# Graph attention over typed edges followed by two-expert feed-forward per node

A Trainium2 kernel in raw Bass, and a series of changes to it. Each change is traced through the code, then its result is given.

The kernel runs in stages over 30 node tiles: `node_stage` builds features and right logits, `edge_stage` does segment softmax attention, `route_stage` picks two experts per node, and `expert_stage` and `combine_stage` apply and sum them. The edge stage walks 498 pairs in 32 groups (30 of 16 pairs, then 10 and 8), with `meta`, `gath` and `hot` double-buffered by group parity. Within a period the Pool engine gathers rows, the scalar engine makes one-hot matrices and exponentials, the tensor engine transposes and sums, and the vector engine scans for maxima, scales and accumulates into `acc`. The expert stage walks 37 slot tiles of 256 rows with rows and weights double-buffered by tile parity. Explicit semaphore counts order the engines, and `Chain` orders dependent vector instructions through a running count on `v_step`.

## The inputs

The reference program's inputs, by name, type and shape:

~~~text
x: float32 [3750, 256]
src: int32 [120000]
dst: int32 [120000]
edge_type_8: int32 [120000]
L0_gnn_conv_weights: float32 [8, 4, 256, 64]
L0_gnn_attn_l: float32 [8, 4, 64]
L0_gnn_attn_r: float32 [8, 4, 64]
L0_gnn_h_bias: float32 [256]
L0_ffn_Wr: float32 [256, 8]
L0_ffn_br: float32 [8]
L0_ffn_ln_g: float32 [8, 256]
L0_ffn_ln_b: float32 [8, 256]
L0_ffn_W1: float32 [8, 256, 1024]
L0_ffn_b1: float32 [8, 1024]
L0_ffn_W2: float32 [8, 1024, 256]
L0_ffn_b2: float32 [8, 256]
~~~

## The kernel

This version passes the check below. Parts that the changes do not touch are left out, as marked.

~~~python
from contextlib import ExitStack
import numpy as np
import concourse.bass as bass
import concourse.mybir as mybir
F32 = mybir.dt.float32
I32 = mybir.dt.int32
U32 = mybir.dt.uint32
ALU = mybir.AluOpType
ACT = mybir.ActivationFunctionType
AX = mybir.AxisListType
P = 128
N_NODES = 3750
N_EDGES = 120000
D = 256
HEADS = 4
HD = D // HEADS
RELS = 8
EXPERTS = 8
HID = 1024
TILES = -(-N_NODES // P)
ROWS = TILES * P
KD = D // P
KH = HID // P
FW = D + HEADS
UNIT = 128
BLK = 2
EBLOCKS = -(-N_EDGES // (BLK * UNIT))
CHUNK_ROWS = (EBLOCKS + 1) * BLK
PAIRS = EBLOCKS + TILES - 1
GB = 16
GU = GB * BLK
assert GU * HEADS == P
SIZES = [GB] * ((PAIRS - 18) // GB) + [10, 8]
GROUPS = len(SIZES)
BASES = [sum(SIZES[:g]) for g in range(GROUPS)]
assert sum(SIZES) == PAIRS and all(n % 2 == 0 and 0 < n <= GB for n in SIZES)
QUAD = 4
BIG = 1.0e38
EPS = 1e-5
SLOPE = 0.2
LBP = 67
LBJ = EBLOCKS // LBP
assert LBP * LBJ == EBLOCKS
SLOT_TILE = 256
SLOT_TILES = (2 * ROWS + EXPERTS * (SLOT_TILE - 1)) // SLOT_TILE
SLOTS = SLOT_TILES * SLOT_TILE
# ... lines 47 to 52 left out
C_W = C_SLOT + SLOT_TILES
# ... lines 54 to 76 left out
class Chain:
    def __init__(self, eng, sem):
        self.eng, self.sem, self.base, self.n = eng, sem, 0, 0
    def start(self, base):
        self.base, self.n = base, 0
    def __call__(self, ins):
        ins.then_inc(self.sem, 1)
        self.n += 1
        self.eng.wait_ge(self.sem, self.base + self.n)
def wait_apart(pool, sem, value, carrier):
    pool.wait_ge(sem, value)
    pool.sem_inc(carrier, 1)
# ... lines 89 to 96 left out
def node_stage(nc, sb, x, conv, conv_t, attn, edges, numbers_dram, feats, slots_x, cst_dram):
    with ExitStack() as ctx:
        def t(name, shape, dt=F32):
            return ctx.enter_context(nc.sbuf_tensor(name, shape, dt))
        def sem(name):
            return ctx.enter_context(nc.semaphore(name))
        W = D + 2 * HEADS
        BUFS = 3
        BATCHES = ((0, 6), (6, 18), (18, TILES))
# ... lines 106 to 128 left out
        psF = ctx.enter_context(nc.psum_tensor("psF", [P, BUFS, 2, 512], F32))
        psT = ctx.enter_context(nc.psum_tensor("psT", [P, 512], F32))
        psW = ctx.enter_context(nc.psum_tensor("psW", [P, 512], F32))
# ... lines 132 to 155 left out
        def evacuate(eng, copy, mine, done, i):
# ... lines 157 to 159 left out
            for n in range(4 * i, 4 * i + 4):
# ... lines 161 to 165 left out
                copy(er_sb[:, i].rearrange("p (h r) -> p r h", r=RELS)[:, 2 * pair:2 * pair + 2],
                     psF[:, n % BUFS, :, FW:W]).then_inc(done, 1)
        with nc.Block() as block:
            @block.sync
            def _(sp):
# ... lines 171 to 183 left out
                for i in range(TILES):
# ... lines 185 to 189 left out
                    if i == 2:
                        sp.wait_ge(acc_zero, 1)
                        sp.dma_start(slots_x.rearrange("(k p) f -> p k f", p=P),
                                     acc[:, 0:1, 0:D].to_broadcast([P, SLOTS // P, D])).then_inc(slots_zero, 16)
                for q in range(2):
                    sp.wait_ge(row_stored[q], 16 * (TILES // 2))
                sp.wait_ge(slots_zero, 16)
            @block.gpsimd
            def _(pool):
                pool.memset(acc[:], 0.0).then_inc(acc_zero, 1)
            @block.vector
            def _(dve):
# ... lines 202 to 214 left out
                def normalise(i):
                    if i >= 2:
                        dve.wait_ge(xT_ready, i - 1)
                    dve.tensor_scalar(xh[:, i % 2], xs[:, i], mean[:, i:i + 1], rstd[:, i:i + 1],
                                      ALU.subtract, ALU.mult).then_inc(xh_ready, 1)
# ... lines 220 to 226 left out
                def pass_pairs():
                    dve.wait_ge(counted, 1)
                    step(dve.tensor_tensor(stair[:], psW[0:steps, 0:1], cst[0:steps, C_NUMBER:C_NUMBER + 1], ALU.add))
                    dve.tensor_scalar(passed[:], numbers[:], stair[:], None, ALU.is_gt).then_inc(passed_ready, 1)
                def place_pairs():
                    dve.wait_ge(placed, 1)
# ... lines 233 to 273 left out
            def _(act):
                def deviation(b):
                    lo, hi = BATCHES[b]
                    act.wait_ge(var_ready, b + 1)
                    act.activation(std[:, lo:hi], std[:, lo:hi], ACT.Sqrt, bias=eps[:]).then_inc(std_ready, 1)
                deviation(0)
                deviation(1)
                for i in range(TILES):
                    act.wait_ge(xT_ready, i + 1)
                    act.copy(xT[:, i % 2].rearrange("p k c -> p (k c)"), psT[:, 0:D]).then_inc(xT_copied, 1)
                    if i == 1:
                        deviation(2)
                    evacuate(act, act.copy, on_act, copied_act, i)
            @block.tensor
            def _(pe):
                def turn(i):
                    pe.wait_ge(xh_ready, i + 1)
                    if i >= 1:
                        pe.wait_ge(xT_copied, i)
                    for k in range(KD):
                        ins = pe.transpose(psT[:, k * P:(k + 1) * P], xh[:, i % 2, k * P:(k + 1) * P], ident)
                    ins.then_inc(xT_ready, 1)
                pe.wait_ge(attn_ready, 1)
                pe.wait_ge(wt_in, 16 * KD)
# ... lines 298 to 330 left out
def edge_stage(nc, sb, edges, feats):
    with ExitStack() as ctx:
        def t(name, shape, dt=F32):
            return ctx.enter_context(nc.sbuf_tensor(name, shape, dt))
        def psum(name, shape):
            return ctx.enter_context(nc.psum_tensor(name, shape, F32))
        def sem(name):
            return ctx.enter_context(nc.semaphore(name))
# ... lines 339 to 370 left out
        BANKS = 3
# ... lines 372 to 376 left out
        S_ET, S_LV, S_YZ, S_PHI, S_DT = 0, 128, 288, 352, 356
        SLOTS_Q = GU // QUAD
        LAG = 3
        PQ = QUAD // BLK
# ... lines 381 to 390 left out
        edge_rows = edges.rearrange("t h c e -> (t h) (c e)")
        def quads(g):
            if not isinstance(g, int):
                return SLOTS_Q
            return SIZES[g] // PQ if 0 <= g < GROUPS else 0
        def pairs_before(g):
            return BASES[g] if isinstance(g, int) else g * GB
        def quads_before(g):
            return BASES[g] // PQ if isinstance(g, int) else g * SLOTS_Q
        def landed(g, q):
            if isinstance(g, int):
                return 16 * BLK * sum(SIZES[q:g + 1:2])
            return 8 * BLK * GB * g + 16 * BLK * GB - 8 * BLK * GB * q
        def each_period(eng, body, first, last_loop):
            for g in range(first):
                body(g, g % 2)
            loops = (last_loop + 1 - first) // 2
            with eng.Fori(0, loops) as i:
                for k in range(2):
                    body(i * 2 + (first + k), (first + k) % 2)
            for g in range(first + 2 * loops, GROUPS):
                body(g, g % 2)
        def there(g):
            return not isinstance(g, int) or 0 <= g < GROUPS
        LAST_LOOP = GROUPS - 4
        with nc.Block() as block:
            @block.sync
            def _(sp):
                def load_meta(g, q):
                    for b in range(GB):
                        r = sp.value_load(pair_row[0:1, bass.ds(g, 1), b], min_val=0, max_val=(CHUNK_ROWS - BLK) * HEADS)
                        sp.dma_start(meta[b * BLK * HEADS:(b + 1) * BLK * HEADS, q],
                                     edge_rows[bass.ds(r, BLK * HEADS), :]).then_inc(meta_in[q], 16)
                load_meta(0, 0)
                load_meta(1, 1)
                def period(g, q):
                    if there(g + 2):
                        sp.wait_ge(rows_ready, g + 1)
                        load_meta(g + 2, q)
                each_period(sp, period, 1, LAST_LOOP)
            @block.gpsimd
            def _(pool):
                def gather_features(g, q, reuse=True):
                    wait_apart(pool, idx_ready, g + 1, carrier)
                    for j in range(quads(g)):
                        if reuse:
                            wait_apart(pool, sum_ready, pairs_before(g - 2) + PQ * j + PQ, carrier)
                        for u in range(j * QUAD, (j + 1) * QUAD):
                            pool.indirect_dma_start(gath[:, q, u], None, feats,
                                                    bass.IndirectOffsetOnAxis(ap=idxT[:, q, u:u + 1], axis=0)).then_inc(gath_in[q], 16)
                each_period(pool, lambda g, q: gather_features(g, q, not isinstance(g, int) or g >= 2), 2, GROUPS - 3)
            @block.vector
            def _(dve):
                step = Chain(dve, v_step)
                def meta_rows(g, q):
                    dve.wait_ge(meta_in[q], 8 * GB * g + 16 * GB - 8 * GB * q)
                    dst, src, typ = (meta[:, q, k * UNIT:(k + 1) * UNIT] for k in range(3))
                    dve.scalar_tensor_tensor(rows[:, 0], src, float(RELS), typ, ALU.mult, ALU.add)
                    dve.tensor_copy(rows[:, 2], typ)
                    dve.tensor_scalar(rows[:, 1], dst, sb["tile_off"][:, bass.ds(g, 1)], None, ALU.add).then_inc(rows_ready, 1)
                    dve.wait_ge(rows_ready, g + 1)
                    dve.tensor_scalar(cat[:, q, 2:4], rows[:, 1, 0:UNIT:UNIT - 1], 64.0, sb["tile_of"][:, bass.ds(g, 1)],
                                      ALU.mult, ALU.add)
                    dve.tensor_copy(cat[:, q, 4:5], rows[:, 1, 0:1])
                    dve.memset(reset[:, q, 0:UNIT + 1:UNIT], 0.0)
                    step(dve.tensor_tensor(reset[:, q, 1:UNIT], rows[:, 1, 1:UNIT], rows[:, 1, 0:UNIT - 1], ALU.not_equal))
                    dve.tensor_scalar(reset[:, q, 1:UNIT], reset[:, q, 1:UNIT], -BIG, None, ALU.mult)
                def meta_columns(g, q):
                    dve.wait_ge(rowsT_ready, g + 1)
                    step(dve.tensor_tensor(typeT[:, q], psS[:, 2 * P:3 * P:HEADS].unsqueeze(2).to_broadcast([P, GU, RELS]),
                                           iota8.unsqueeze(1).to_broadcast([P, GU, RELS]), ALU.is_equal))
                    dve.tensor_copy(idxT[:, q], psS[:, 0:P:HEADS])
                    dve.tensor_scalar(ndlT[:, q], psS[:, P:2 * P:HEADS], -1.0, None, ALU.mult).then_inc(idx_ready, 1)
                def pick_right(g, q):
                    dve.wait_ge(er_done, quads_before(g) + quads(g))
                    all4 = er_all[:].rearrange("p (u h r) -> p u h r", u=GU, r=RELS)
                    step(dve.tensor_tensor(all4, psE[:].rearrange("p b (u h r) -> p (b u) h r", r=RELS, h=HEADS),
                                           typeT[:, q].unsqueeze(2).to_broadcast([P, GU, HEADS, RELS]), ALU.mult))
                    step(dve.tensor_reduce(er_e[:], all4, AX.X, ALU.add))
                def logits(g, q):
                    dve.wait_ge(gath_in[q], landed(g, q))
                    e0 = e_sb[:, 0].rearrange("p (u h) -> p u h", h=HEADS)
                    step(dve.tensor_tensor(e0, gath[:, q, :, D:FW], er_e[:], ALU.add))
                    dve.scalar_tensor_tensor(e_sb[:, 1], e_sb[:, 0], SLOPE, e_sb[:, 0], ALU.mult, ALU.max).then_inc(e_ready, 1)
                def chunk_maxima(g, q):
                    fwd, bwd = reset[:, q, 0:UNIT], reset[:, q, UNIT:0:-1]
                    dve.wait_ge(eT_ready, g + 1)
                    step(dve.tensor_tensor_scan(seg[:, 0], fwd, psS[:, S_ET:S_ET + UNIT], -BIG, ALU.add, ALU.max))
                    step(dve.tensor_tensor_scan(seg[:, 1, ::-1], bwd, seg[:, 0, ::-1], -BIG, ALU.add, ALU.max))
                    step(dve.tensor_copy(cat[:, q, 0:2], seg[:, 1, 0:UNIT:UNIT - 1]))
                    dve.tensor_tensor(spread[:], cat[:, q].unsqueeze(2).to_broadcast([P, 5, GU]),
                                      masku.unsqueeze(1).to_broadcast([P, 5, GU]), ALU.mult).then_inc(spread_ready, 1)
                def chain_maxima(g, q):
                    lf, ll, kf, kl, fp = (psS[0:HEADS, S_LV + k * GU:S_LV + (k + 1) * GU] for k in range(5))
                    k_last, r_last = lv[:, 0], lv[:, 1]
                    go_on, no_go, single, both, m_first, tail = (lv[:, k] for k in range(2, 8))
                    used = SIZES[g] * BLK if isinstance(g, int) else GU
                    dve.wait_ge(lv_ready, g + 1)
                    step(dve.tensor_copy(k_last[:, 1:GU + 1], kl))
                    dve.tensor_scalar(first_hot[:], iota[0:HEADS, :], fp[:, 0:1], None, ALU.is_equal)
                    step(dve.tensor_tensor(go_on[:, 0:GU], kf, k_last[:, 0:GU], ALU.is_equal))
                    dve.tensor_tensor(single[:, 0:GU], kf, k_last[:, 1:GU + 1], ALU.is_equal)
# ... lines 493 to 503 left out
                    step(dve.tensor_tensor(yz[:, 0], yz[:, 0], m_first[:, 0:GU], ALU.max))
                    step(dve.tensor_tensor(phi_log[:], r_last[:, 0:1], yz[:, 0, 0:1], ALU.subtract))
                    step(dve.tensor_tensor(phi_log[:], phi_log[:], go_on[:, 0:1], ALU.mult))
                    dve.tensor_scalar(phi_diag[:], ident[0:HEADS, 0:HEADS], phi_log[:], None, ALU.mult).then_inc(yz_ready, 1)
                    dve.tensor_copy(k_last[:, 0:1], k_last[:, used:used + 1])
                    step(dve.tensor_copy(r_last[:, 0:1], r_last[:, used:used + 1]))
                def shifts(g, q):
                    fwd, bwd = reset[:, q, 0:UNIT], reset[:, q, UNIT:0:-1]
                    dve.wait_ge(yzT_ready, g + 1)
                    step(dve.tensor_tensor(yz_all[:], psS[:, S_YZ:S_YZ + 2 * GU].rearrange("p (y u) -> p y u", y=2),
                                           masku.unsqueeze(1).to_broadcast([P, 2, GU]), ALU.mult))
                    step(dve.tensor_reduce(yz_col[:], yz_all[:], AX.X, ALU.add))
                    step(dve.tensor_tensor_scan(seg[:, 0], fwd, seg[:, 1], yz_col[:, 0:1], ALU.add, ALU.max))
                    step(dve.tensor_tensor_scan(seg[:, 1, ::-1], bwd, seg[:, 0, ::-1], yz_col[:, 1:2], ALU.add, ALU.max))
                    dve.tensor_tensor(dn[:], psS[:, S_ET:S_ET + UNIT], seg[:, 1], ALU.subtract).then_inc(dn_ready, 1)
                def tile_acc(g, b):
                    d = dve.value_load(pair_tile[0:1, bass.ds(g, 1), b], min_val=0, max_val=TILES - 1)
                    return acc[:, bass.ds(d, 1), :].rearrange("p a w -> p (a w)")
                def scale(g, q, j):
                    if j >= quads(g):
                        return
                    feat = gath[:, q, j * QUAD:(j + 1) * QUAD, 0:D].rearrange("p u (h d) -> p u h d", h=HEADS)
                    alpha = psA[:, j * QUAD * HEADS:(j + 1) * QUAD * HEADS].rearrange("p (u h) -> p u h", h=HEADS)
                    dve.tensor_tensor(feat, feat, alpha.unsqueeze(3).to_broadcast([P, QUAD, HEADS, HD]),
                                      ALU.mult).then_inc(scaled, 1)
                def add(g, j):
                    if j >= quads(g):
                        return
                    for b in range(PQ * j, PQ * j + PQ):
                        into = tile_acc(g, b)
                        dve.wait_ge(sum_ready, pairs_before(g) + b + 1)
                        dve.tensor_tensor(into, into, psP[:, b % BANKS, 0:FW], ALU.add).then_inc(sum_used, 1)
                        dve.wait_ge(sum_used, pairs_before(g) + b + 1)
                def carry_over(g):
                    into = tile_acc(g, 0)
                    dve.tensor_tensor(into[:, D:FW], into[:, D:FW], phi[:], ALU.mult)
                    feat = into[:, 0:D].rearrange("p (h d) -> p h d", h=HEADS)
                    step(dve.tensor_tensor(feat, feat, phi[:].unsqueeze(2).to_broadcast([P, HEADS, HD]), ALU.mult))
                dve.memset(lv[:, 0, 0:1], -1.0)
                step(dve.memset(lv[:, 1, 0:1], -BIG))
                step(dve.memset(lv[:, 5, GU:GU + 1], 0.0))
                meta_rows(0, 0)
                meta_columns(0, 0)
                meta_rows(1, 1)
                meta_columns(1, 1)
                pick_right(0, 0)
                STEPS = 29
                prologue = []
                def period(g, q):
                    if not isinstance(g, int) or g == LAST_LOOP + 1:
                        if not prologue:
                            prologue.append(step.base + step.n)
                        step.start(prologue[0] + (g - 1) * STEPS)
                    before = g - 1
                    logits(g, q)
                    add(before, 2)
                    scale(before, 1 - q, 4)
                    chunk_maxima(g, q)
                    add(before, 3)
                    scale(before, 1 - q, 5)
                    chain_maxima(g, q)
                    add(before, 4)
                    scale(before, 1 - q, 6)
                    scale(before, 1 - q, 7)
                    shifts(g, q)
                    add(before, 5)
                    add(before, 6)
                    dve.wait_ge(exp_ready, g + 1)
                    scale(g, q, 0)
                    if there(g + 2):
                        meta_rows(g + 2, q)
                    add(before, 7)
                    carry_over(g)
                    scale(g, q, 1)
                    if there(g + 2):
                        meta_columns(g + 2, q)
                    add(g, 0)
                    scale(g, q, 2)
                    add(g, 1)
                    scale(g, q, 3)
                    if there(g + 1):
                        pick_right(g + 1, 1 - q)
                    assert isinstance(g, int) or step.n == STEPS, step.n
                each_period(dve, period, 1, LAST_LOOP)
                last, q = GROUPS - 1, (GROUPS - 1) % 2
                for j in range(2, SLOTS_Q):
                    add(last, j)
                    scale(last, q, j + 2)
            @block.scalar
            def _(act):
                def one_hot(g, q, j):
                    if j >= quads(g):
                        return
                    if j == 0:
                        act.wait_ge(idx_ready, g + 1)
                    if not isinstance(g, int) or g >= 2:
                        act.wait_ge(sum_ready, pairs_before(g - 2) + PQ * j + PQ)
                    for k in range(QUAD):
                        u = j * QUAD + k
                        ins = act.activation(square[:, j % 2, k], iota, ACT.Square, bias=ndlT[:, q, u:u + 1])
                    ins.then_inc(squared, 1)
                    act.wait_ge(squared, quads_before(g) + j + 1)
                    act.activation(hot[:, q, j * QUAD:(j + 1) * QUAD], square[:, j % 2], ACT.Relu, bias=1.0,
                                   scale=-1.0).then_inc(hot_ready, 1)
                def copy(g, j):
                    if j >= quads(g):
                        return
                    act.wait_ge(hotT_ready, quads_before(g) + j + 1)
                    act.copy(hotT[:, j % 2], psOT[:]).then_inc(hotT_copied, 1)
                def both(g, q, js):
                    for j in js:
                        one_hot(g, q, j)
                        if j:
                            copy(g, j - 1)
                both(0, 0, range(SLOTS_Q))
                copy(0, SLOTS_Q - 1)
                def period(g, q):
                    both(g + 1, 1 - q, range(5))
                    act.wait_ge(dnT_ready, g + 1)
                    act.activation(phi[:], psS[:, S_PHI:S_PHI + HEADS], ACT.Exp)
                    act.activation(psA[:, 0:P], psS[:, S_DT:S_DT + P], ACT.Exp)
                    act.activation(gath[:, q, :, D:FW], psS[:, S_DT:S_DT + P].rearrange("p (u h) -> p u h", h=HEADS),
                                   ACT.Exp).then_inc(exp_ready, 1)
                    both(g + 1, 1 - q, range(5, SLOTS_Q))
                    copy(g + 1, SLOTS_Q - 1)
                each_period(act, period, 1, LAST_LOOP)
            @block.tensor
            def _(pe):
                def meta_rows(g):
                    pe.wait_ge(rows_ready, g + 1)
                    for k in range(3):
                        ins = pe.transpose(psS[:, k * P:(k + 1) * P], rows[:, k], ident)
                    ins.then_inc(rowsT_ready, 1)
                def turn(g, q, j):
                    if j >= quads(g):
                        return
                    pe.wait_ge(hot_ready, quads_before(g) + j + 1)
                    if j or not isinstance(g, int) or g > 0:
                        pe.wait_ge(hotT_copied, quads_before(g) + j)
                    for k in range(QUAD):
                        ins = pe.transpose(psOT[:, k * P:(k + 1) * P], hot[:, q, j * QUAD + k], ident)
                    ins.then_inc(hotT_ready, 1)
                def right_logits(g, j):
                    if not 0 <= j < quads(g):
                        return
                    W = RELS * HEADS
                    tables = []
                    for b in range(PQ * j, PQ * j + PQ):
                        d = pe.value_load(pair_tile[0:1, bass.ds(g, 1), b], min_val=0, max_val=TILES - 1)
                        tables.append(er_sb[:, bass.ds(d, 1), :].rearrange("p a c -> p (a c)"))
                    pe.wait_ge(hotT_copied, quads_before(g) + j + 1)
                    for k in range(QUAD):
                        u = j * QUAD + k
                        ins = pe.matmul(psE[:, u * W // 512, u * W % 512:u * W % 512 + W], hotT[:, j % 2, k * P:(k + 1) * P],
                                        tables[k // BLK], start=True, stop=True)
                    ins.then_inc(er_done, 1)
                def total(g, q, j):
                    if j >= quads(g):
                        return
                    pe.wait_ge(scaled, quads_before(g) + j + 1)
                    for b in range(PQ * j, PQ * j + PQ):
                        if b >= BANKS:
                            pe.wait_ge(sum_used, pairs_before(g) + b - BANKS + 1)
                        elif not isinstance(g, int) or g > 0:
                            pe.wait_ge(sum_used, pairs_before(g))
                        for u in range(b * BLK, (b + 1) * BLK):
                            ins = pe.matmul(psP[:, b % BANKS, 0:FW], hot[:, q, u], gath[:, q, u],
                                            start=u % BLK == 0, stop=u % BLK == BLK - 1)
                        ins.then_inc(sum_ready, 1)
                meta_rows(0)
                meta_rows(1)
                for j in range(SLOTS_Q):
                    turn(0, 0, j)
                    right_logits(0, j - 1)
                right_logits(0, SLOTS_Q - 1)
                def period(g, q):
                    def slot(s):
                        turn(g + 1, 1 - q, s)
                        if s == 0:
                            pe.wait_ge(e_ready, g + 1)
                            pe.transpose(psS[:, S_ET:S_ET + P], e_sb[:, 1], ident).then_inc(eT_ready, 1)
                        right_logits(g + 1, s - 1)
                        if s == 5 and there(g + 2):
                            meta_rows(g + 2)
                        if s < SLOTS_Q - LAG:
                            total(g - 1, 1 - q, s + LAG)
                        else:
                            total(g, q, s - (SLOTS_Q - LAG))
                    slot(0)
                    slot(1)
                    pe.wait_ge(spread_ready, g + 1)
                    pe.matmul(psS[0:HEADS, S_LV:S_LV + 5 * GU], selh, spread[:].rearrange("p k u -> p (k u)"),
                              start=True, stop=True).then_inc(lv_ready, 1)
                    slot(2)
                    pe.wait_ge(yz_ready, g + 1)
                    pe.matmul(psS[:, S_PHI:S_PHI + HEADS], first_hot[:], phi_diag[:], start=True, stop=True)
                    pe.matmul(psS[:, S_YZ:S_YZ + 2 * GU], selht, yz[:].rearrange("p y u -> p (y u)"),
                              start=True, stop=True).then_inc(yzT_ready, 1)
                    slot(3)
                    pe.wait_ge(dn_ready, g + 1)
                    pe.transpose(psS[:, S_DT:S_DT + P], dn[:], ident).then_inc(dnT_ready, 1)
                    for s in range(4, SLOTS_Q):
                        slot(s)
                    right_logits(g + 1, SLOTS_Q - 1)
                each_period(pe, period, 1, LAST_LOOP)
                for j in range(LAG, SLOTS_Q):
                    total(GROUPS - 1, (GROUPS - 1) % 2, j)
def route_stage(nc, sb, bias, wr, br, slots_x):
    with ExitStack() as ctx:
        def t(name, shape, dt=F32):
            return ctx.enter_context(nc.sbuf_tensor(name, shape, dt))
        def sem(name):
            return ctx.enter_context(nc.semaphore(name))
        TE = TILES * EXPERTS
        cst, acc, xs, slot_i, weight = sb["cst"], sb["acc"], sb["xs"], sb["slot_i"], sb["weight"]
        ident = cst[:, C_ID:C_ID + P]
        bias_all = t("bias_all", [P, D])
        wr_sb = t("wr_sb", [P, KD, EXPERTS])
        br_all = t("br_all", [P, EXPERTS])
# ... lines 723 to 751 left out
        psT = ctx.enter_context(nc.psum_tensor("psT_r", [P, 2, 512], F32))
        psL = ctx.enter_context(nc.psum_tensor("psL", [P, 512], F32))
        psC = ctx.enter_context(nc.psum_tensor("psC_r", [P, 2, 512], F32))
# ... lines 755 to 765 left out
        with nc.Block() as block:
            @block.sync
            def _(sp):
                sp.dma_start(bias_all[:], bias.to_broadcast([P, D])).then_inc(small_in, 16)
                sp.dma_start(wr_sb[:], wr.rearrange("(k p) e -> p k e", p=P)).then_inc(small_in, 16)
                sp.dma_start(br_all[:], br.to_broadcast([P, EXPERTS])).then_inc(small_in, 16)
            @block.scalar
            def _(act):
                act.wait_ge(var_ready, 1)
                act.activation(std[:], std[:], ACT.Sqrt, bias=eps[:]).then_inc(std_ready, 1)
                with act.Fori(0, TILES // 2) as i:
                    for q in range(2):
                        act.wait_ge(xtT_ready, i * 2 + q + 1)
                        act.copy(xtT[:, q].rearrange("p k c -> p (k c)"), psT[:, q, 0:D]).then_inc(xtT_copied, 1)
                act.wait_ge(var_ready, 2)
                act.activation(std[:], std[:], ACT.Sqrt, bias=eps[:]).then_inc(std_ready, 1)
                act.wait_ge(shifted, 1)
                act.activation(prob[:], prob[:], ACT.Exp).then_inc(exped, 1)
            @block.tensor
            def _(pe):
                pe.wait_ge(small_in, 48)
                for i in range(TILES):
                    pe.wait_ge(xt_ready, i + 1)
                    if i >= 2:
                        pe.wait_ge(xtT_copied, i - 1)
                    for k in range(KD):
                        ins = pe.transpose(psT[:, i % 2, k * P:(k + 1) * P], xt[:, i, k * P:(k + 1) * P], ident)
                    ins.then_inc(xtT_ready, 1)
                    for j in ([i - 1] if i >= 1 else []) + ([i] if i == TILES - 1 else []):
                        pe.wait_ge(xtT_copied, j + 1)
                        for k in range(KD):
                            ins = pe.matmul(psL[:, j * EXPERTS:(j + 1) * EXPERTS], xtT[:, j % 2, k], wr_sb[:, k],
                                            start=k == 0, stop=k == KD - 1)
                ins.then_inc(logits_ready, 1)
                pe.wait_ge(mask_ready, 1)
                counts = mask[:].rearrange("p e t -> p (e t)")
                pe.matmul(psC[:, 0, 0:TE], cst[:, C_TRI:C_TRI + P], counts, start=True, stop=True)
                pe.matmul(psC[:, 1, 0:TE], ones[:], counts, start=True, stop=True).then_inc(counted, 1)
            @block.vector
            def _(dve):
# ... lines 806 to 880 left out
                step(dve.tensor_copy(sb["expert_of"][:], owner[:]))
                def to_send(at, q):
                    dve.tensor_copy(slot_col[:, q], slot_i[:, :, bass.ds(at, 1)].rearrange("p k a -> p (k a)"))
                    dve.tensor_scalar(xn[:, q], tile(xt, at), mean[:, bass.ds(at, 1)], rstd[:, bass.ds(at, 1)],
# ... lines 885 to 892 left out
            def _(pool):
                with pool.Fori(0, TILES // 2) as i:
                    for q in range(2):
                        wait_apart(pool, xn_ready, i * 2 + q + 1, carrier)
                        for k in range(2):
                            pool.indirect_dma_start(slots_x, bass.IndirectOffsetOnAxis(ap=slot_col[:, q, k:k + 1], axis=0),
                                                    xn[:, q], None).then_inc(scattered[q], 16)
                for q in range(2):
                    pool.wait_ge(scattered[q], 32 * (TILES // 2))
def expert_stage(nc, sb, experts1, experts2, b2, slots_x, slots_y):
    with ExitStack() as ctx:
        def t(name, shape, dt=F32):
            return ctx.enter_context(nc.sbuf_tensor(name, shape, dt))
        def sem(name):
            return ctx.enter_context(nc.semaphore(name))
        HALVES = SLOT_TILE // P
        MG = 512 // SLOT_TILE
        GROUPS_H = KH // MG
        BANKS = 4
        N = SLOT_TILES
# ... lines 913 to 920 left out
        psX = ctx.enter_context(nc.psum_tensor("psX", [P, 2, 512], F32))
        psH = ctx.enter_context(nc.psum_tensor("psH", [P, BANKS, 512], F32))
        psY = ctx.enter_context(nc.psum_tensor("psY", [P, 2, 512], F32))
# ... lines 924 to 930 left out
        H_CREDIT = BANKS * MG
        Y_CREDIT = 2 * HALVES
# ... lines 933 to 936 left out
        def bank(q, g):
            return (q * GROUPS_H + g) % BANKS
        def each_tile(eng, body):
            loops = (N - 2) // 2
# ... lines 941 to 945 left out
        with nc.Block() as block:
            @block.sync
            def _(sp):
                def expert(s):
                    return sp.value_load(sb["expert_of"][0:1, bass.ds(s, 1)], min_val=0, max_val=EXPERTS - 1)
                def load_rows(s, q):
                    sp.dma_start(xrow[:, q], slots_x[bass.ds(s * SLOT_TILE, SLOT_TILE), :].rearrange(
                        "(j p) f -> p j f", p=P)).then_inc(x_in[q], 16)
                def load_first(e, q):
                    sp.dma_start(w1buf[:, q], experts1[bass.ds(e * P, P), :]).then_inc(w1_in[q], 16)
                def load_second(e, q):
                    sp.dma_start(w2buf[:, q], experts2[bass.ds(e * P, P), :]).then_inc(w2_in[q], 16)
                    sp.dma_start(b2_all[:, q], b2[bass.ds(e, 1), :].to_broadcast([P, D])).then_inc(w2_in[q], 16)
                load_rows(0, 0)
                e0 = expert(0)
                load_first(e0, 0)
                load_rows(1, 1)
                e1 = expert(1)
                load_first(e1, 1)
                load_second(e0, 0)
                load_second(e1, 1)
                def body(s, q, has_next, has_after):
                    if has_after:
                        sp.wait_ge(xT_ready, s + 1)
                        load_rows(s + 2, q)
                        e = expert(s + 2)
                        sp.wait_ge(h_used, s * KH + KH + H_CREDIT)
                        load_first(e, q)
                    sp.wait_ge(y_copied, s * HALVES + HALVES + Y_CREDIT)
                    if has_after:
                        load_second(e, q)
                    sp.dma_start(slots_y[bass.ds(s * SLOT_TILE, SLOT_TILE), :].rearrange("(j p) f -> p j f", p=P),
                                 yrow[:, q]).then_inc(y_stored[q], 16)
                each_tile(sp, body)
                sp.wait_ge(y_stored[0], 16 + 16 * ((N + 1) // 2))
                sp.wait_ge(y_stored[1], 16 + 16 * (N // 2))
            @block.tensor
            def _(pe):
                def turn(s, q, first=False):
                    pe.wait_ge(x_in[q], (s - q) * 8 + 16)
                    if not first:
                        pe.wait_ge(xe_ready, s - 1)
                    for k in range(KD):
                        for j in range(HALVES):
                            ins = pe.transpose(psX[:, q, k * SLOT_TILE + j * P:k * SLOT_TILE + (j + 1) * P],
                                               xrow[:, q, j, k * P:(k + 1) * P], ident)
                    ins.then_inc(xT_ready, 1)
                def first_layer(s, q):
                    pe.wait_ge(xe_ready, s + 1)
# ... lines 995 to 1015 left out
                def body(s, q, has_next, has_after):
                    if has_next:
                        first_layer(s + 1, 1 - q)
                    if has_after:
                        turn(s + 2, q)
                    second_layer(s, q)
                each_tile(pe, body)
            @block.scalar
            def _(act):
                act.sem_inc(h_used, H_CREDIT)
                def body(s, q, has_next, has_after):
                    act.wait_ge(y_copied, s * HALVES - HALVES + Y_CREDIT)
                    for m in range(KH):
                        if m % MG == 0:
                            act.wait_ge(h_ready, s * GROUPS_H + m // MG + 1)
                        act.activation(hT[:, q, m], psH[:, bank(q, m // MG), (m % MG) * SLOT_TILE:(m % MG + 1) * SLOT_TILE],
                                       ACT.Gelu, bias=w1buf[:, q, E1_B1 + m:E1_B1 + m + 1]).then_inc(h_used, 1)
                each_tile(act, body)
            @block.vector
            def _(dve):
                dve.sem_inc(y_copied, Y_CREDIT)
                dve.sem_inc(y_stored[0], 16)
                dve.sem_inc(y_stored[1], 16)
                def affine(s, q, first=False):
                    dve.wait_ge(xT_ready, s + 1)
                    dve.wait_ge(w1_in[q], (s - q) * 8 + 16)
                    if not first:
                        dve.wait_ge(h_ready, s * GROUPS_H - GROUPS_H)
                    for k in range(KD):
                        ins = dve.tensor_scalar(xeT[:, q, k], psX[:, q, k * SLOT_TILE:(k + 1) * SLOT_TILE],
                                                w1buf[:, q, E1_G + k:E1_G + k + 1], w1buf[:, q, E1_B + k:E1_B + k + 1],
                                                ALU.mult, ALU.add)
                    ins.then_inc(xe_ready, 1)
                affine(0, 0, first=True)
                affine(1, 1, first=True)
                def body(s, q, has_next, has_after):
                    if has_after:
                        affine(s + 2, q)
                    dve.wait_ge(w2_in[q], (s - q) * 16 + 32)
                    dve.wait_ge(y_stored[q], (s - q) * 8 + 16)
                    for j in range(HALVES):
                        dve.wait_ge(y_ready, s * HALVES + j + 1)
                        dve.tensor_tensor(yrow[:, q, j], psY[:, j, 0:D], b2_all[:, q], ALU.add).then_inc(y_copied, 1)
                each_tile(dve, body)
def combine_stage(nc, sb, slots_y, out):
    with ExitStack() as ctx:
        xs, weight = sb["xs"], sb["weight"]
        slot_col = ctx.enter_context(nc.sbuf_tensor("slot_col_c", [P, 4, 2], I32))
        ys = ctx.enter_context(nc.sbuf_tensor("ys", [P, 4, 2, D], F32))
        copied = ctx.enter_context(nc.semaphore("slots_copied"))
        landed = [ctx.enter_context(nc.semaphore(f"y_landed{q}")) for q in range(4)]
        carrier = ctx.enter_context(nc.semaphore("carrier_c"))
        half = ctx.enter_context(nc.semaphore("half_summed"))
        summed = ctx.enter_context(nc.semaphore("summed"))
        stored = ctx.enter_context(nc.semaphore("out_stored"))
        WHOLE = TILES // 2
        with nc.Block() as block:
            @block.gpsimd
            def _(pool):
                with pool.Fori(0, WHOLE) as i:
                    for q in range(2):
                        at = i * 2 + q
                        pool.wait_ge(summed, at + 1)
                        pool.tensor_copy(slot_col[:, q], sb["slot_i"][:, :, bass.ds(at, 1)].rearrange(
                            "p k a -> p (k a)")).then_inc(copied, 1)
                        wait_apart(pool, copied, at + 1, carrier)
                        for k in range(2):
                            pool.indirect_dma_start(ys[:, q, k], None, slots_y, bass.IndirectOffsetOnAxis(
                                ap=slot_col[:, q, k:k + 1], axis=0)).then_inc(landed[q], 16)
            @block.vector
            def _(dve):
                dve.sem_inc(summed, 2)
                with dve.Fori(0, WHOLE) as i:
                    for q in range(2):
                        at = i * 2 + q
                        row = xs[:, bass.ds(at, 1), :].rearrange("p a f -> p (a f)")
                        dve.wait_ge(landed[q], i * 32 + 32)
                        dve.scalar_tensor_tensor(row, ys[:, q, 0], weight[:, 0, bass.ds(at, 1)], row,
                                                 ALU.mult, ALU.add).then_inc(half, 1)
                        dve.wait_ge(half, at + 1)
                        dve.scalar_tensor_tensor(row, ys[:, q, 1], weight[:, 1, bass.ds(at, 1)], row,
                                                 ALU.mult, ALU.add).then_inc(summed, 1)
            @block.sync
            def _(sp):
                with sp.Fori(0, TILES) as i:
                    sp.wait_ge(summed, i + 3)
                    sp.dma_start(out[bass.ds(i * P, P), :], xs[:, bass.ds(i, 1), :].rearrange("p a f -> p (a f)")).then_inc(stored, 16)
                sp.wait_ge(stored, 16 * TILES)
def build(nc, ins, out):
    feats = nc.dram_tensor("feats", (ROWS * RELS, FW), F32, kind="Internal").ap()
    slots_x = nc.dram_tensor("slots_x", (SLOTS, D), F32, kind="Internal").ap()
    slots_y = nc.dram_tensor("slots_y", (SLOTS, D), F32, kind="Internal").ap()
    with ExitStack() as ctx:
        def keep(name, shape, dt=F32):
            return ctx.enter_context(nc.sbuf_tensor(name, shape, dt))
# ... lines 1111 to 1129 left out
def kernel(x, src, dst, edge_type_8, L0_gnn_conv_weights, L0_gnn_attn_l, L0_gnn_attn_r, L0_gnn_h_bias, L0_ffn_Wr,
# ... lines 1131 to 1161 left out
    ins = {name: nc.dram_tensor(f"in_{name}", a.shape, mybir.dt.from_np(a.dtype), kind="ExternalInput").ap()
           for name, a in arrays.items()}
    out = nc.dram_tensor("out", (ROWS, D), F32, kind="ExternalOutput").ap()
# ... lines 1165 to 1168 left out
~~~

## The check

Each version is built for the chip and then run in the instruction-level simulator with its race detector on. The run must end, and the outputs must be finite and agree with the reference within bounds. A version can fail by a data race (a PSUM bank conflict among them), a semaphore race, a deadlock, NaN or inf, wrong values, a read of memory that it has not written, or a refusal by the build. The simulator fills memory that was never written with NaN and refuses most reads of bytes that still belong to an earlier tile.

## Change 1, to the kernel above

~~~diff
--- before.py
+++ after.py
@@ -964,10 +964,13 @@
                 load_first(e1, 1)
                 load_second(e0, 0)
                 load_second(e1, 1)
+                sp.wait_ge(xT_ready, 1)
+                load_rows(2, 0)
                 def body(s, q, has_next, has_after):
+                    if not isinstance(s, int) or s + 3 < N:
+                        sp.wait_ge(xT_ready, s + 2)
+                        load_rows(s + 3, 1 - q)
                     if has_after:
-                        sp.wait_ge(xT_ready, s + 1)
-                        load_rows(s + 2, q)
                         e = expert(s + 2)
                         sp.wait_ge(h_used, s * KH + KH + H_CREDIT)
                         load_first(e, q)
~~~

The sync engine now issues each `load_rows` one tile earlier, fetching tile 2 before `body` and tile `s + 3` at the top of `body`. Two things are to be checked: whether `xT_ready` at `s + 2` shows that `xrow[:, 1 - q]` has been fully read before it is refilled, and whether every looped `s` keeps `s + 3` below `N`.

`turn(s, q)` reads `xrow[:, q]` with four transposes and raises `xT_ready` on the last. The Trainium skill's TensorE page states that matmuls, which include transposes, complete in program order, so `s + 2` covers turns 0 to s + 1. Tile s + 1 is the previous occupant of `xrow[:, 1 - q]`, which is therefore free. Count 1 frees `xrow[:, 0]` for tile 2 likewise. That turn also waited for its own load, so one load at a time is in flight on `x_in[1 - q]`: tile 1 brings 16, tile 3 brings 32, and `turn(3, 1)` waits for (3 - 1) * 8 + 16 = 32.

The wait closes no circle. The rows of tile s + 1 were requested in body s - 2 or the prologue, and `load_first` for tile s, which feeds `first_layer(s)` ahead of that turn, also precedes body s.

`N` is 9720 // 256 = 37 and `loops` is 17, one tile per parity in each trip, so looped `s` is 0 to 33. Then 33 + 3 = 36 is the last tile. For 34 to 36 the test `s + 3 < N` is false.

Verdict: it passes the check.

Result: the version passed the check.

## Change 2, to the kernel above

~~~diff
--- before.py
+++ after.py
@@ -516,9 +516,14 @@
                     step(dve.tensor_tensor_scan(seg[:, 0], fwd, seg[:, 1], yz_col[:, 0:1], ALU.add, ALU.max))
                     step(dve.tensor_tensor_scan(seg[:, 1, ::-1], bwd, seg[:, 0, ::-1], yz_col[:, 1:2], ALU.add, ALU.max))
                     dve.tensor_tensor(dn[:], psS[:, S_ET:S_ET + UNIT], seg[:, 1], ALU.subtract).then_inc(dn_ready, 1)
-                def tile_acc(g, b):
-                    d = dve.value_load(pair_tile[0:1, bass.ds(g, 1), b], min_val=0, max_val=TILES - 1)
-                    return acc[:, bass.ds(d, 1), :].rearrange("p a w -> p (a w)")
+                def load_tiles(g, j):
+                    if j >= quads(g):
+                        return None
+                    at = []
+                    for b in range(PQ * j, PQ * j + PQ):
+                        d = dve.value_load(pair_tile[0:1, bass.ds(g, 1), b], min_val=0, max_val=TILES - 1)
+                        at.append(acc[:, bass.ds(d, 1), :].rearrange("p a w -> p (a w)"))
+                    return at
                 def scale(g, q, j):
                     if j >= quads(g):
                         return
@@ -526,16 +531,14 @@
                     alpha = psA[:, j * QUAD * HEADS:(j + 1) * QUAD * HEADS].rearrange("p (u h) -> p u h", h=HEADS)
                     dve.tensor_tensor(feat, feat, alpha.unsqueeze(3).to_broadcast([P, QUAD, HEADS, HD]),
                                       ALU.mult).then_inc(scaled, 1)
-                def add(g, j):
+                def add(g, j, into):
                     if j >= quads(g):
                         return
                     for b in range(PQ * j, PQ * j + PQ):
-                        into = tile_acc(g, b)
                         dve.wait_ge(sum_ready, pairs_before(g) + b + 1)
-                        dve.tensor_tensor(into, into, psP[:, b % BANKS, 0:FW], ALU.add).then_inc(sum_used, 1)
+                        dve.tensor_tensor(into[b % PQ], into[b % PQ], psP[:, b % BANKS, 0:FW], ALU.add).then_inc(sum_used, 1)
                         dve.wait_ge(sum_used, pairs_before(g) + b + 1)
-                def carry_over(g):
-                    into = tile_acc(g, 0)
+                def carry_over(g, into):
                     dve.tensor_tensor(into[:, D:FW], into[:, D:FW], phi[:], ALU.mult)
                     feat = into[:, 0:D].rearrange("p (h d) -> p h d", h=HEADS)
                     step(dve.tensor_tensor(feat, feat, phi[:].unsqueeze(2).to_broadcast([P, HEADS, HD]), ALU.mult))
@@ -555,31 +558,36 @@
                             prologue.append(step.base + step.n)
                         step.start(prologue[0] + (g - 1) * STEPS)
                     before = g - 1
+                    sums2, sums3 = load_tiles(before, 2), load_tiles(before, 3)
                     logits(g, q)
-                    add(before, 2)
+                    add(before, 2, sums2)
                     scale(before, 1 - q, 4)
                     chunk_maxima(g, q)
-                    add(before, 3)
+                    add(before, 3, sums3)
                     scale(before, 1 - q, 5)
+                    sums4 = load_tiles(before, 4)
                     chain_maxima(g, q)
-                    add(before, 4)
+                    add(before, 4, sums4)
                     scale(before, 1 - q, 6)
                     scale(before, 1 - q, 7)
+                    sums5, sums6 = load_tiles(before, 5), load_tiles(before, 6)
                     shifts(g, q)
-                    add(before, 5)
-                    add(before, 6)
+                    add(before, 5, sums5)
+                    add(before, 6, sums6)
                     dve.wait_ge(exp_ready, g + 1)
                     scale(g, q, 0)
+                    sums7, sums0 = load_tiles(before, 7), load_tiles(g, 0)
                     if there(g + 2):
                         meta_rows(g + 2, q)
-                    add(before, 7)
-                    carry_over(g)
+                    add(before, 7, sums7)
+                    carry_over(g, sums0[0])
                     scale(g, q, 1)
+                    sums1 = load_tiles(g, 1)
                     if there(g + 2):
                         meta_columns(g + 2, q)
-                    add(g, 0)
+                    add(g, 0, sums0)
                     scale(g, q, 2)
-                    add(g, 1)
+                    add(g, 1, sums1)
                     scale(g, q, 3)
                     if there(g + 1):
                         pick_right(g + 1, 1 - q)
@@ -587,8 +595,8 @@
                 each_period(dve, period, 1, LAST_LOOP)
                 last, q = GROUPS - 1, (GROUPS - 1) % 2
                 for j in range(2, SLOTS_Q):
-                    add(last, j)
                     scale(last, q, j + 2)
+                    add(last, j, load_tiles(last, j))
             @block.scalar
             def _(act):
                 def one_hot(g, q, j):
~~~

The vector engine now reads the `pair_tile` entries ahead through `load_tiles` and passes the accumulator views to `add` and `carry_over`; the final loop runs `scale` before `add`. Two things are to be checked: whether each view still names its own pair's tile in `acc` while several loaded values are live, and whether the final loop's order satisfies the waits on `scaled`, `sum_ready` and `sum_used`.

`load_tiles(g, j)` reads `pair_tile` for b = 2j and 2j + 1 and appends one view of `acc` per pair. `add` indexes `into[b % PQ]` with `PQ` = 2, so b meets the view loaded for b, and `sums0[0]` is pair 0 for `carry_over`. Four values are live at most, such as those of `sums2` and `sums3`. A loaded value survives later loads: `right_logits` keeps two in `tables`, and the sync engine uses `e0` in `load_second` after `e1` is loaded. A view holds an address only, and the waits inside `add` still order the data. Where a quad is absent, `load_tiles` returns `None` and `add` returns before using it.

The last group has 8 pairs, so `quads(31)` is 4. In the final loop `scale(last, q, j + 2)` starts at quad 4 and returns every time. Its four scales were issued in period 31, taking `scaled` to 245 + 4 = 249, all that `total` awaits. Only `add` for quads 2 and 3 remains. `total` for b = 6 needs `sum_used` 494, raised by b = 3 in period 31; b = 7 needs 495, raised by b = 4 here. Nothing waits in a circle.

Verdict: it passes the check.

Result: the version passed the check.

## Change 3, on top of change 1

~~~diff
--- before.py
+++ after.py
@@ -682,7 +682,7 @@
                         if s == 0:
                             pe.wait_ge(e_ready, g + 1)
                             pe.transpose(psS[:, S_ET:S_ET + P], e_sb[:, 1], ident).then_inc(eT_ready, 1)
-                        right_logits(g + 1, s - 1)
+                        right_logits(g + 1, s)
                         if s == 5 and there(g + 2):
                             meta_rows(g + 2)
                         if s < SLOTS_Q - LAG:
@@ -704,7 +704,6 @@
                     pe.transpose(psS[:, S_DT:S_DT + P], dn[:], ident).then_inc(dnT_ready, 1)
                     for s in range(4, SLOTS_Q):
                         slot(s)
-                    right_logits(g + 1, SLOTS_Q - 1)
                 each_period(pe, period, 1, LAST_LOOP)
                 for j in range(LAG, SLOTS_Q):
                     total(GROUPS - 1, (GROUPS - 1) % 2, j)
~~~

Within `period`, the tensor engine now runs `right_logits` for quad `s` in slot `s` rather than in the following slot. Two things are to be checked: whether the scalar engine can raise `hotT_copied` for quad `s` without needing anything the tensor engine issues after that wait, and whether `pick_right` has finished reading `psE` before quad 0 of the next group overwrites it.

In slot s, `right_logits(g + 1, s)` waits for `copy(g + 1, s)`. The scalar engine's `both` runs that copy after `one_hot(g + 1, s + 1)`, which needs `sum_ready` for quad s + 1 of group g - 1. Period g - 1 issued that group's totals for quads 0 to 2, and slot t issues quad t + 3 for t below 5. Before slot s, quads through s + 2 (at most 7) are out, so quad s + 1 is among them. The copy's `hotT_ready` comes from `turn` just above the wait.

Quads 0 to 3 are copied before the scalar engine waits on `dnT_ready`. Quad 4 is copied after it, and the tensor engine issues that transpose between slots 3 and 4. Quad 7 is copied by the closing `copy(g + 1, SLOTS_Q - 1)`. No copy needs a later tensor instruction.

`pick_right(g, q)` reads `psE` under `step`, which waits for completion. `logits(g, q)` follows and raises `e_ready` to g + 1. Slot 0 waits for that count before its `e_sb` transpose, and `right_logits(g + 1, 0)` stands after it. `psE` is free when quad 0 is written, and slots 0 to 7 still give one `er_done` increment per quad.

Verdict: it passes the check.

Result: the version passed the check.

## Change 4, to the kernel above

~~~diff
--- before.py
+++ after.py
@@ -547,13 +547,14 @@
                 meta_rows(1, 1)
                 meta_columns(1, 1)
                 pick_right(0, 0)
-                STEPS = 29
-                prologue = []
+                count = {}
                 def period(g, q):
-                    if not isinstance(g, int) or g == LAST_LOOP + 1:
-                        if not prologue:
-                            prologue.append(step.base + step.n)
-                        step.start(prologue[0] + (g - 1) * STEPS)
+                    if isinstance(g, int):
+                        if g == LAST_LOOP + 1:
+                            step.start(count["before"] + (g - 1) * count["period"])
+                    else:
+                        count.setdefault("before", step.base + step.n)
+                        step.start(count["before"] + (g - 1) * count.get("period", 0))
                     before = g - 1
                     logits(g, q)
                     add(before, 2)
@@ -583,7 +584,9 @@
                     scale(g, q, 3)
                     if there(g + 1):
                         pick_right(g + 1, 1 - q)
-                    assert isinstance(g, int) or step.n == STEPS, step.n
+                    if not isinstance(g, int):
+                        count.setdefault("period", step.n)
+                        assert count["period"] == step.n
                 each_period(dve, period, 1, LAST_LOOP)
                 last, q = GROUPS - 1, (GROUPS - 1) % 2
                 for j in range(2, SLOTS_Q):
~~~

The constant `STEPS` is replaced by a per-period step count recorded in `count` while `period` is traced, and the bases given to `step.start` are computed from it. Two things are to be checked: whether the base in each looped body advances with the `v_step` increments of every earlier period, and whether the base at `LAST_LOOP + 1` equals the total reached when the loop ends.

The prologue makes 8 steps (2 memsets, 4 in the meta calls, 2 in `pick_right`) and period 0 makes 29, so `count["before"]` is 37. The loop traces two bodies, `g` = 2i + 1 and 2i + 2. While the first is traced, "period" is not yet recorded, so `count.get("period", 0)` gives 0 and the base is 37 + (g - 1) * 0. That is a constant 37 on every trip. The second body sees 29 and is right.

On trip 0 the constant fits. When trip 1 begins with `g` = 3, `v_step` stands at 37 + 58 = 95. `logits` writes `e_sb[:, 0]` and its `step` should wait for 96, yet it waits for 38, long since reached. The next instruction reads `e_sb[:, 0]` to form `e_sb[:, 1]` with nothing showing that the write has finished. The Trainium skill's VectorE page states that the pipeline drain does not make a same-engine read after write safe. This is a data race.

At `LAST_LOOP + 1` = 29 the base is 37 + 28 * 29 = 849, and 28 looped periods of 29 steps reach exactly that. The assertion compares only step counts, 29 in both bodies.

Verdict: it fails with a data race.

Result: the version failed with a data race.

~~~text
RaceCondition: Single-core race (core 0)
READ(e_sb) without proper synchronization with prior op WRITE(e_sb) which is DVE instruction #427, but this READ is only synchronized with DVE instructions through #426.
Prior Instruction I-4022 : DVE TensorTensor wait:S[gath_in1]>=R[DVE_tmp_4019] out=[dt.float32@e_sb_set:[[256, 128], [1, 128]]] in=[dt.float32@gath_set+8576:[[16640, 128], [260, 32], [1, 4]], dt.float32@er_e_set:[[128, 128], [1, 128]]] op=AluOpType.add  update:S[v_step_edges]++1
[cut]
~~~
